# Layers 2 and 3 with the weight product moved ahead of the adjacency product, and the layer-2 products computed during the attention layer's last deferred batch

A Trainium2 kernel in Tile, reviewed for correctness before it was run.

## The reference

~~~python
import numpy as np
import jax
import jax.numpy as jnp
def _softmax(x, axis=-1):
    return jax.nn.softmax(x, axis=axis)
def _gelu(x):
    return jax.nn.gelu(x, approximate=True)
def _silu(x):
    return jax.nn.silu(x)
def _sigmoid(x):
    return jax.nn.sigmoid(x)
def _layernorm(x, axis=-1, eps=1e-5):
    m = jnp.mean(x, axis=axis, keepdims=True)
    v = jnp.var(x, axis=axis, keepdims=True)
    return (x - m) / jnp.sqrt(v + eps)
def _scatter_add(tgt, idx, src, axis=0):
    return tgt.at[idx].add(src)
def _segment_sum(src, seg, n):
    return jax.ops.segment_sum(src, seg, n)
kernel_name = 'mk_adj_resnorm_d4_adj_256_1f9602'
def setup_inputs(seed: int = 0):
    np.random.seed(seed)
    _w = jnp.asarray
    def _rec_inputs():
        import jax
        import jax.numpy as jnp
        _gk = jax.random.key(seed)
        x = -0.0002928 + 1 * jax.random.normal(jax.random.fold_in(_gk, 1), (4096, 256), jnp.float32)
        _a = jax.random.bernoulli(jax.random.fold_in(_gk, 2), 0.00390625, (4096, 4096))
        _a = jnp.logical_or(_a, jnp.swapaxes(_a, -1, -2))
        _a = jnp.logical_or(_a, jnp.eye(4096, dtype=bool))
        _af = _a.astype(jnp.float32)
        adj = _af
        return x, adj
    x, adj = _rec_inputs()
    def _L0_gnn_setup():
        import jax, jax.numpy as jnp
        import numpy as np
        N = 16384
        D_IN = 256
        D_OUT = 256
        EDGE_P = 0.002
        key = jax.random.key(seed)
        k1, k2, k3 = jax.random.split(key, 3)
        x = jax.random.normal(k1, (N, D_IN), dtype=jnp.float32)
        adj = (jax.random.uniform(k2, (N, N), dtype=jnp.float32) < EDGE_P).astype(jnp.float32)
        W = jax.random.normal(k3, (2 * D_IN, D_OUT), dtype=jnp.float32) * (1.0 / np.sqrt(2 * D_IN))
        b = jnp.zeros((D_OUT,), dtype=jnp.float32)
        return {'x': x, 'adj': adj, 'W': W, 'b': b}
    _L0_gnn_all = _L0_gnn_setup()
    _L0_gnn_in = {k: v for k, v in _L0_gnn_all.items() if k in ('W', 'b', )}
    del _L0_gnn_all
    def _L1_gnn_setup():
        import jax, jax.numpy as jnp
        import numpy as np
        D_IN = 256
        D_ATTN = 64
        STEPS = 2
        TOP_P = 0.9
        TAU = 1.0
        LN_EPS = 1e-05
        N_NODES = 8192
        def _top_p_attention(X, W1, W2, W3):
            q = X @ W1.T @ W2.T
            k = X @ W3.T
            logits = q @ k.T / TAU
            probs = jax.nn.softmax(logits, axis=-1)
            idx = jnp.argsort(-probs, axis=-1)
            sp = jnp.take_along_axis(probs, idx, axis=-1)
            cs = jnp.cumsum(sp, axis=-1)
            keep_sorted = cs - sp < TOP_P
            rows = jnp.arange(probs.shape[0])[:, None]
            mask = jnp.zeros(probs.shape, dtype=bool).at[rows, idx].set(keep_sorted)
            A = probs * mask
            return A / jnp.maximum(A.sum(-1, keepdims=True), 1e-12)
        key = jax.random.key(seed)
        ks = jax.random.split(key, 8)
        N, d, da, steps = (N_NODES, D_IN, D_ATTN, STEPS)
        X = jax.random.normal(ks[0], (N, d), dtype=jnp.float32)
        S = jax.random.uniform(ks[1], (N, N), dtype=jnp.float32)
        W1 = jax.random.normal(ks[2], (da, d), dtype=jnp.float32) / np.sqrt(d)
        W2 = jax.random.normal(ks[3], (da, da), dtype=jnp.float32) / np.sqrt(da)
        W3 = jax.random.normal(ks[4], (da, d), dtype=jnp.float32) / np.sqrt(d)
        U1 = jax.random.normal(ks[5], (steps, d, d), dtype=jnp.float32) / np.sqrt(d)
        U2 = jax.random.normal(ks[6], (steps, d, d), dtype=jnp.float32) / np.sqrt(d)
        ln_g = jnp.ones((d,), dtype=jnp.float32)
        ln_b = jnp.zeros((d,), dtype=jnp.float32)
        return {'X': X, 'S': S, 'W1': W1, 'W2': W2, 'W3': W3, 'U1': U1, 'U2': U2, 'ln_g': ln_g, 'ln_b': ln_b}
    _L1_gnn_all = _L1_gnn_setup()
    _L1_gnn_in = {k: v for k, v in _L1_gnn_all.items() if k in ('W1', 'W2', 'W3', 'U1', 'U2', 'ln_g', 'ln_b', )}
    del _L1_gnn_all
    def _L2_gnn_setup():
        import jax, jax.numpy as jnp
        import numpy as np
        N = 8192
        D = 256
        OUT = 256
        AVG_DEG = 32
        key = jax.random.key(seed)
        k1, k2, k3, k4, k5 = jax.random.split(key, 5)
        node_features = jax.random.normal(k1, (N, D), dtype=jnp.float32)
        edge_features = jax.random.normal(k2, (N, N), dtype=jnp.float32)
        u = jax.random.uniform(k3, (N, N), dtype=jnp.float32)
        adj = jnp.where(u < AVG_DEG / N, 1.0, 0.0).astype(jnp.float32)
        stdv = 1.0 / np.sqrt(OUT)
        weight = jax.random.uniform(k4, (2 * D + 1, OUT), minval=-stdv, maxval=stdv, dtype=jnp.float32)
        bias = jax.random.uniform(k5, (OUT,), minval=-stdv, maxval=stdv, dtype=jnp.float32)
        return {'node_features': node_features, 'edge_features': edge_features, 'adj': adj, 'weight': weight, 'bias': bias}
    _L2_gnn_all = _L2_gnn_setup()
    _L2_gnn_in = {k: v for k, v in _L2_gnn_all.items() if k in ('weight', 'bias', )}
    del _L2_gnn_all
    def _L3_gnn_setup():
        import jax, jax.numpy as jnp
        import numpy as np
        N = 8192
        IN_DIM = 256
        OUT_DIM = 256
        key = jax.random.key(seed)
        k1, k2, k3, k4 = jax.random.split(key, 4)
        x = jax.random.normal(k1, (N, IN_DIM), dtype=jnp.float32)
        adj = jax.random.uniform(k2, (N, N), dtype=jnp.float32)
        bound = 1.0 / np.sqrt(IN_DIM)
        W = jax.random.uniform(k3, (IN_DIM, OUT_DIM), dtype=jnp.float32, minval=-bound, maxval=bound)
        b = jax.random.uniform(k4, (OUT_DIM,), dtype=jnp.float32, minval=-bound, maxval=bound)
        return {'x': x, 'adj': adj, 'W': W, 'b': b}
    _L3_gnn_all = _L3_gnn_setup()
    _L3_gnn_in = {k: v for k, v in _L3_gnn_all.items() if k in ('W', 'b', )}
    del _L3_gnn_all
    return {
        "x": x,
        "adj": adj,
        "L0_gnn_W": _L0_gnn_in["W"],
        "L0_gnn_b": _L0_gnn_in["b"],
        "L1_gnn_W1": _L1_gnn_in["W1"],
        "L1_gnn_W2": _L1_gnn_in["W2"],
        "L1_gnn_W3": _L1_gnn_in["W3"],
        "L1_gnn_U1": _L1_gnn_in["U1"],
        "L1_gnn_U2": _L1_gnn_in["U2"],
        "L1_gnn_ln_g": _L1_gnn_in["ln_g"],
        "L1_gnn_ln_b": _L1_gnn_in["ln_b"],
        "L2_gnn_weight": _L2_gnn_in["weight"],
        "L2_gnn_bias": _L2_gnn_in["bias"],
        "L3_gnn_W": _L3_gnn_in["W"],
        "L3_gnn_b": _L3_gnn_in["b"],
    }
def reference(x, adj, L0_gnn_W, L0_gnn_b, L1_gnn_W1, L1_gnn_W2, L1_gnn_W3, L1_gnn_U1, L1_gnn_U2, L1_gnn_ln_g, L1_gnn_ln_b, L2_gnn_weight, L2_gnn_bias, L3_gnn_W, L3_gnn_b):
    import jax
    import jax.numpy as jnp
    def _L0_gnn_ref(x, adj, W, b):
        import jax, jax.numpy as jnp
        import numpy as np
        N = 16384
        D_IN = 256
        D_OUT = 256
        EDGE_P = 0.002
        deg = jnp.sum(adj, axis=1, keepdims=True)
        agg = adj @ x / jnp.maximum(deg, 1.0)
        h = jnp.concatenate([x, agg], axis=-1)
        return jax.nn.relu(h @ W + b)
    def _L1_gnn_ref(X, S, W1, W2, W3, U1, U2, ln_g, ln_b):
        import jax, jax.numpy as jnp
        import numpy as np
        D_IN = 256
        D_ATTN = 64
        STEPS = 2
        TOP_P = 0.9
        TAU = 1.0
        LN_EPS = 1e-05
        N_NODES = 8192
        def _top_p_attention(X, W1, W2, W3):
            q = X @ W1.T @ W2.T
            k = X @ W3.T
            logits = q @ k.T / TAU
            probs = jax.nn.softmax(logits, axis=-1)
            idx = jnp.argsort(-probs, axis=-1)
            sp = jnp.take_along_axis(probs, idx, axis=-1)
            cs = jnp.cumsum(sp, axis=-1)
            keep_sorted = cs - sp < TOP_P
            rows = jnp.arange(probs.shape[0])[:, None]
            mask = jnp.zeros(probs.shape, dtype=bool).at[rows, idx].set(keep_sorted)
            A = probs * mask
            return A / jnp.maximum(A.sum(-1, keepdims=True), 1e-12)
        N = X.shape[0]
        R = S + jnp.eye(N, dtype=X.dtype)
        R = R / R.sum(-1, keepdims=True)
        Z = jnp.zeros_like(X)
        Xf = X
        Xa = X
        for n in range(STEPS):
            A = _top_p_attention(Xa, W1, W2, W3)
            Xf = R @ Xf
            Xa = A @ Xa
            Z = Z + Xf @ U1[n].T + Xa @ U2[n].T
        h = X + Z
        mu = h.mean(-1, keepdims=True)
        var = jnp.mean((h - mu) ** 2, axis=-1, keepdims=True)
        return (h - mu) / jnp.sqrt(var + LN_EPS) * ln_g + ln_b
    def _L2_gnn_ref(node_features, edge_features, adj, weight, bias):
        import jax, jax.numpy as jnp
        import numpy as np
        N = 8192
        D = 256
        OUT = 256
        AVG_DEG = 32
        neighbor_node_features = adj @ node_features
        neighbor_edge_features = jnp.einsum('ij,ji->i', adj, edge_features)[:, None]
        support = jnp.concatenate((node_features, neighbor_node_features, neighbor_edge_features), axis=1)
        return support @ weight + bias
    def _L3_gnn_ref(x, adj, W, b):
        import jax, jax.numpy as jnp
        import numpy as np
        N = 8192
        IN_DIM = 256
        OUT_DIM = 256
        n = adj.shape[0]
        A_hat = adj + jnp.eye(n, dtype=adj.dtype)
        degree = A_hat.sum(axis=1)
        d_inv_sqrt = degree ** (-0.5)
        A_norm = A_hat * d_inv_sqrt[:, None] * d_inv_sqrt[None, :]
        out = A_norm @ x
        out = out @ W + b
        return jax.nn.relu(out)
    x = _layernorm(x + _L0_gnn_ref(x, adj, L0_gnn_W, L0_gnn_b), axis=-1)
    x = _layernorm(x + _L1_gnn_ref(x, adj, L1_gnn_W1, L1_gnn_W2, L1_gnn_W3, L1_gnn_U1, L1_gnn_U2, L1_gnn_ln_g, L1_gnn_ln_b), axis=-1)
    x = _layernorm(x + _L2_gnn_ref(x, adj, adj, L2_gnn_weight, L2_gnn_bias), axis=-1)
    x = _layernorm(x + _L3_gnn_ref(x, adj, L3_gnn_W, L3_gnn_b), axis=-1)
    return x
~~~

## The kernel before

This version passed the check below.

Parts that the change does not touch are left out, as marked.

~~~python
import math
from contextlib import ExitStack, nullcontext
import numpy as np
import concourse.bass as bass
import concourse.tile as tile
from concourse import mybir
from concourse.masks import make_identity
from concourse._compat import with_exitstack
F32 = mybir.dt.float32
I32 = mybir.dt.int32
U8 = mybir.dt.uint8
F32R = mybir.dt.float32r
AF = mybir.ActivationFunctionType
ALU = mybir.AluOpType
AX = mybir.AxisListType
PSUM = bass.MemoryType.PSUM
DRAM = bass.MemoryType.DRAM
P = 128
D = 256
DA = 64
STEPS = 2
TOP_P = 0.9
LN_EPS = 1e-5
UPPER = -4096
BITS_HI = 0x3F800001
ALL_BITS = 30
NG = 16
PROBES = 5
LATER = (1, 4)
KEPT = 16
MATCHES_LATER = 3
MATCHES = 1
PAD = 8 * MATCHES_LATER
AIM = 0.65
TINY = 1e-18
@with_exitstack
def gnn_stack(ctx, tc, x, adjt, adjn, w0, b0, w1, w2t, w3t, u1t, u2t, ln_g, ln_b, w2, b2, w3, b3, out):
    nc = tc.nc
    N = x.shape[0]
    NT = N // P
    LC = min(512, N)
    NLC = N // LC
    JP = min(8, NT)
    NJP = NT // JP
    J0 = min(4, NT)
    BITS_LO = int(np.array(0.09 / N, np.float32).view(np.int32))
    const = ctx.enter_context(tc.tile_pool(name="const", bufs=1))
    xpool = ctx.enter_context(tc.tile_pool(name="xpool", bufs=1))
    hpool = ctx.enter_context(tc.tile_pool(name="hpool", bufs=1))
    work = ctx.enter_context(tc.tile_pool(name="work", bufs=2))
    dram = ctx.enter_context(tc.tile_pool(name="dram", bufs=1, space=DRAM))
    ps_two = ctx.enter_context(tc.tile_pool(name="ps_two", bufs=1, space=PSUM))
    ps_acc = ctx.enter_context(tc.tile_pool(name="ps_acc", bufs=1, space=PSUM))
    ps_tr = ctx.enter_context(tc.tile_pool(name="ps_tr", bufs=2, space=PSUM))
    ps_lg = ctx.enter_context(tc.tile_pool(name="ps_lg", bufs=2, space=PSUM))
    mm_bank = ps_two.tile([P, 2, D], F32, name="mm_bank")
    acc_bank = ps_two.tile([P, 2, D], F32, name="acc_bank")
    turns = {"mm": 0, "acc": 0}
    def half(bank):
        turns[bank] ^= 1
        return (mm_bank if bank == "mm" else acc_bank)[:, turns[bank], :]
    def load_bcast(pool, src, name):
        t = pool.tile([P, src.shape[0]], F32, name=name)
        nc.scalar.dma_start(t, src[None, :].to_broadcast([P, src.shape[0]]))
        return t
    keys = ExitStack()
    kS = keys.enter_context(tc.tile_pool(name="keys", bufs=1)).tile([P, N], F32R, name="kS")
    ident = const.tile([P, P], F32, name="ident")
    make_identity(nc, ident)
    ones_col = const.tile([P, 1], F32, name="ones_col")
    nc.vector.memset(ones_col, 1.0)
    mhalf = const.tile([P, 1], F32, name="mhalf")
    nc.vector.memset(mhalf, -0.5)
    rs = const.tile([P, NT], F32, name="rs")
    dinv = const.tile([P, NT], F32, name="dinv")
    nef = const.tile([P, NT], F32, name="nef")
    wq_sb = const.tile([P, 2, 2 * DA], F32, name="wq_sb")
    w3t_sb = const.tile([P, 2, 2 * DA], F32, name="w3t_sb")
    x1_d = dram.tile([N, D], F32, name="x1_d")
    x1b_d = dram.tile([N, D], F32, name="x1b_d")
    x2_d = dram.tile([N + P, D], F32, name="x2_d")
    x3_d = dram.tile([N, D], F32, name="x3_d")
    xa_d = dram.tile([N + P, D], F32, name="xa_d")
    xf_d = dram.tile([N, D], F32, name="xf_d")
    list_d = [dram.tile([N + P, 1], I32, name=f"list{n}_d") for n in range(STEPS)]
    adj8_d = [dram.tile([P, NT, P], U8, name=f"adj8_{it}_d") for it in range(NT)]
    h_d = dram.tile([N + P, D], F32, name="h_d")
    k_d = dram.tile([N + P, P], F32, name="k_d")
    blank = const.tile([P, NT], I32, name="blank")
    nc.gpsimd.iota(blank, pattern=[[1, NT]], base=0, channel_multiplier=NT)
    nc.vector.tensor_scalar(blank, blank, P - 1, None, op0=ALU.bitwise_and)
    nc.vector.tensor_scalar(blank, blank, float(N), None, op0=ALU.add)
    for t in list_d:
        nc.sync.dma_start(t[:N, :].rearrange("(p k) o -> p (k o)", k=NT), blank)
    def rows(t, it):
        return t[it * P : (it + 1) * P, :]
    def all_rows(t):
        return t.rearrange("(t p) d -> p t d", p=P)
    def load_w(pool, src, name):
        t = pool.tile([P, src.shape[0] // P, src.shape[1]], F32, name=name)
        nc.scalar.dma_start(t, src.rearrange("(c p) o -> p c o", p=P))
        return t
    def adj_piece(pool, src, it, c, tag, jp=JP, bufs=4):
        t = pool.tile([P, jp, P], F32R, tag=tag, name=f"{tag}_{it}_{c}", bufs=bufs)
        nc.gpsimd.dma_start(t, src[it, :, c * jp : (c + 1) * jp, :])
        return t
    def split(up, dst, src):
        nc.vector.tensor_scalar(up, src.bitcast(I32), UPPER, None, op0=ALU.bitwise_and)
        nc.scalar.copy(dst[:, :, :D], up.bitcast(F32))
        nc.vector.tensor_sub(dst[:, :, D:], src, up.bitcast(F32))
    def load_halves(scratch, src, queue):
        xh = hpool.tile([P, NT, 2 * D], F32R, tag="H", name="xh")
        W = J0 * D
        for c in range(NT // J0):
            s = slice(c * J0, (c + 1) * J0)
            t, up = (scratch[:, k * W : (k + 1) * W].rearrange("p (j d) -> p j d", d=D) for k in (c % 2, 2 + c % 2))
            if queue is None:
                t = src[:, s, :]
            else:
                queue.dma_start(t, all_rows(src)[:, s, :])
            split(up.bitcast(I32), xh[:, s, :], t)
        return xh
    def adj_matmul(pool, acc, it, halves, jp, each=None):
        for c in range(NT // jp):
            a = adj_piece(pool, adjt, it, c, "adjt", jp)
            for j in range(jp):
                jt = c * jp + j
                nc.tensor.matmul(acc, a[:, j, :], halves(jt), start=(jt == 0), stop=(jt == NT - 1))
            if each is not None:
                each(c, a)
    def transposed(*srcs):
        n = 2 * len(srcs)
        ps = ps_tr.tile([P, 4, P], F32, tag="tr", name="tr")
        for s, src in enumerate(srcs):
            for c in range(2):
                nc.tensor.transpose(ps[:, 2 * s + c, :], src[:, c * P : (c + 1) * P], ident)
        t = work.tile([P, 4, P], F32, tag="xt", name="xt")
        turns["xt"] = nc.scalar.copy(t[:, :n, :], ps[:, :n, :])
        return t
    def ln_stats(t):
        st = work.tile([P, 6], F32, tag="bn6", name="bn6")
        nc.vector.bn_stats(st, t)
        mv = work.tile([P, 2], F32, tag="bn2", name="bn2")
        nc.vector.bn_aggr(mv, st)
        ve = work.tile([P, 1], F32, tag="ve", name="ve")
        nc.vector.tensor_scalar(ve, mv[:, 1:2], LN_EPS, None, op0=ALU.add)
        r = work.tile([P, 1], F32, tag="rstd", name="rstd")
        nc.gpsimd.tensor_tensor(r, ve, mhalf, op=ALU.pow)
        return mv, r
    def ln_apply(dst, t, stats):
        mv, r = stats
        nc.vector.tensor_scalar(dst, t, mv[:, 0:1], r, op0=ALU.subtract, op1=ALU.mult)
    def upper(ps):
        up = work.tile([P, P], I32, tag="upk", name="upk", bufs=1)
        nc.vector.tensor_scalar(up, ps.bitcast(I32), UPPER, None, op0=ALU.bitwise_and)
        return up.bitcast(F32)
    def make_keys(xt, dst):
        ps = ps_lg.tile([P, 512], F32, tag="lg", name="k_ps")
        for c in range(2):
            nc.tensor.matmul(ps[:, :P], w3t_sb[:, c, :], xt[:, c, :], start=(c == 0), stop=(c == 1))
        up = upper(ps[:, :P])
        nc.scalar.copy(dst[:DA, :], up[:DA, :])
        nc.vector.tensor_sub(dst[DA:, :], ps[DA:, :P], up[DA:, :])
    with tc.tile_pool(name="l0", bufs=1) as l0, tc.tile_pool(name="l0w", bufs=2) as l0w:
        x0h = load_halves(l0.tile([P, 4 * J0 * D], F32, name="scratch"), x, nc.scalar)
        w0_sb = load_w(l0, w0, "w0_sb")
        lb_sb = load_bcast(l0, ln_b, "lb_sb")
        b0_sb = load_bcast(l0, b0, "b0_sb")
        w1_sb = l0.tile([DA, D], F32, name="w1_sb")
        nc.scalar.dma_start(w1_sb, w1)
        w2t_sb = l0.tile([DA, DA], F32, name="w2t_sb")
        nc.scalar.dma_start(w2t_sb, w2t)
        for c in range(2):
            ps = half("mm")
            nc.tensor.matmul(ps[:, :DA], w1_sb[:, c * P : (c + 1) * P], w2t_sb, start=True, stop=True)
            for h in range(2):
                nc.scalar.copy(wq_sb[:, c, h * DA : (h + 1) * DA], ps[:, :DA])
        for h in range(2):
            nc.scalar.dma_start(w3t_sb[:, :, h * DA : (h + 1) * DA], w3t.rearrange("(c p) o -> p c o", p=P))
        x1 = xpool.tile([P, NT, D], F32, tag="X", name="x1")
        deg1 = l0.tile([P, NT], F32, name="deg1")
        def l0_main(it):
            acc = ps_acc.tile([P, 512], F32, tag=("acc", "nef")[it % 2], name="acc")
            W = J0 * P
            sums = l0w.tile([P, W], F32, tag="sums", name="sums")
            pieces = []
            def partial(c, a):
                pieces.append(a)
                a = a.bitcast(F32).rearrange("p j i -> p (j i)")
                for k in range(0, JP * P, W):
                    if c == 0 and k == W:
                        nc.vector.tensor_add(sums, a[:, :W], a[:, W : 2 * W])
                    elif c > 0:
                        nc.vector.tensor_add(sums, sums, a[:, k : k + W])
                if c + 1 == NJP:
                    for k in (W // 2, W // 4):
                        nc.vector.tensor_add(sums[:, :k], sums[:, :k], sums[:, k : 2 * k])
            adj_matmul(l0w, acc, it, lambda jt: x0h[:, jt, :], JP, partial)
            return acc, sums, pieces
        def l0_bytes(it, pieces):
            with tc.issue_after(turns["xt"].ins) if it > 0 else nullcontext():
                for c, a in enumerate(pieces):
                    a8 = l0w.tile([P, JP, P], U8, tag="a8", name="a8")
                    nc.scalar.copy(a8, a.bitcast(F32))
                    nc.sync.dma_start(adj8_d[it][:, c * JP : (c + 1) * JP, :], a8)
        def l0_degrees(it, sums):
            pd = half("acc")
            nc.tensor.matmul(pd[:, 0:1], sums[:, :P], ones_col, start=True, stop=True)
            deg = pd[:, 0:1]
            rd = work.tile([P, 1], F32, tag="rdeg", name="rdeg")
            nc.vector.tensor_scalar(rd, deg, 1.0, None, op0=ALU.max)
            nc.vector.reciprocal(rd, rd)
            d1 = deg1[:, it : it + 1]
            nc.vector.tensor_scalar(d1, deg, 1.0, None, op0=ALU.add)
            nc.vector.reciprocal(rs[:, it : it + 1], d1)
            return rd
        def l0_agg(acc, rd):
            agg = l0w.tile([P, D], F32, tag="agg", name="agg")
            nc.scalar.activation(agg, acc[:, :D], AF.Copy, scale=rd)
            nc.vector.scalar_tensor_tensor(agg, acc[:, D:], rd, agg, op0=ALU.mult, op1=ALU.add)
            return agg
        def l0_end(it, agg):
            xi = l0w.tile([P, D], F32, tag="x0i", name="x0i")
            nc.scalar.dma_start(xi, rows(x, it))
            xt = transposed(xi, agg)
            ps = half("mm")
            for c in range(4):
                nc.tensor.matmul(ps, xt[:, c, :], w0_sb[:, c, :], start=(c == 0), stop=(c == 3))
            t = l0w.tile([P, D], F32, tag="t", name="t")
# ... lines 230 to 232 left out
            x1b = l0w.tile([P, D], F32, tag="x1b", name="x1b")
# ... lines 234 to 253 left out
    with tc.tile_pool(name="l1", bufs=1, reuse_waits="tile") as l1:
        cur = {"late": False, "n": 0, "nef_done": False}
        FIRST = [[range(k * NT // 16, (k + 1) * NT // 16) for k in range(2)]]
        FIRST.append([range(5 * NT // 32, 8 * NT // 32), range(8 * NT // 32, 11 * NT // 32)])
        ones_sq = l1.tile([P, P], F32, name="ones_sq")
        nc.vector.memset(ones_sq, 1.0)
        before = l1.tile([P, P], F32, name="before")
        nc.gpsimd.affine_select(before, ones_sq, pattern=[[1, P]], compare_op=ALU.is_gt, fill=0.0, base=0,
                                channel_multiplier=-1)
        ident_r = l1.tile([P, P], F32R, name="ident_r")
        nc.vector.tensor_copy(ident_r, ident)
        upto = l1.tile([P, PAD], F32, name="upto")
        nc.gpsimd.iota(upto, pattern=[[1, PAD]], base=0, channel_multiplier=0, allow_small_or_imprecise_dtypes=True)
        spare = l1.tile([P, 1], F32, name="spare")
        nc.gpsimd.iota(spare, pattern=[[0, 1]], base=N, channel_multiplier=1, allow_small_or_imprecise_dtypes=True)
        spare0 = l1.tile([P, 1], F32, name="spare0")
        nc.vector.memset(spare0, 0.0)
        ids = l1.tile([P, NT], I32, name="ids")
        nc.gpsimd.iota(ids, pattern=[[P, NT]], base=0, channel_multiplier=1)
        slots_of = [l1.tile([P, NT], I32, name=f"slots{n}") for n in range(STEPS)]
        def load_u(n):
            for name, src in (("u1", u1t), ("u2", u2t)):
                t = l1.tile([P, 2, D], F32, tag=name, name=name)
                nc.scalar.dma_start(t, src[n].rearrange("(c p) o -> p c o", p=P))
                cur[name] = t
        def query(xi, xt=None):
# ... lines 280 to 285 left out
            q = [work.tile([P, P], F32R, tag=f"q{k}", name=f"q{k}", bufs=3) for k in range(2)]
# ... lines 287 to 289 left out
        def first_queries(src):
            qs = []
            for i in range(2):
                t = work.tile([P, D], F32, tag="h", name="xq")
# ... lines 294 to 296 left out
        def logits_chunk(l, q, c):
            s = slice(c * LC, (c + 1) * LC)
            pl = ps_lg.tile([P, 512], F32, tag="lg", name="lg")
# ... lines 300 to 305 left out
        def small(tag, w=1, dt=F32, bufs=2):
            if cur["late"]:
                return cur["lw"].tile([P, w], dt, tag=tag, name=f"{tag}_l", bufs=2 if w == 1 else 1)
            return work.tile([P, w], dt, tag=tag, name=tag, bufs=bufs)
        GW = max(N // NG, 8)
        ngr = N // GW
        def groups(src, dst, ngr=ngr):
            for g in range(ngr):
                nc.vector.max(dst[:, 8 * g : 8 * g + 8], src[:, g * GW : (g + 1) * GW])
        NQ = 4
        QW = N // NQ
        spare_row = l1.tile([P, 4 * QW], U8, name="spare_row")
# ... lines 318 to 384 left out
        def tops(st, rounds):
            cand = st["cand"]
            W = 8 * rounds
# ... lines 388 to 398 left out
        def pick(st, rounds):
            top, thr, base = st["top"], st["thr"], st["base"]
            W = 8 * rounds
# ... lines 402 to 487 left out
        def settle(st, loop=False):
# ... lines 489 to 495 left out
            M = 8 * (MATCHES if st["base"] is None else MATCHES_LATER)
# ... lines 497 to 512 left out
        def gather(st, k):
            st["G"][k] = g = cur["w"].tile([P, D], F32, tag="G", name="G", bufs=8)
            nc.gpsimd.indirect_dma_start(
                out=g, out_offset=None, in_=x1_d, in_offset=bass.IndirectOffsetOnAxis(ap=st["at"][:, k : k + 1], axis=0))
        GP = LC // P
        def neighbours(n, i, g, acc_r, pn, xf):
            if g % 2 == 0:
                cur["a8"] = cur["w"].tile([P, 2 * GP, P], U8, tag="adj8", name="adj8", bufs=3)
                nc.sync.dma_start(cur["a8"], adj8_d[i][:, g * GP : (g + 2) * GP, :])
            a = cur["w"].tile([P, GP, P], F32R, tag="adjq", name="adjq", bufs=2)
# ... lines 523 to 528 left out
            if pn is not None:
                if g % (NLC // 2) == 0:
                    cur["b8"] = cur["w"].tile([P, NT // 2, P], U8, tag="adjn8", name="adjn8", bufs=2)
                    nc.gpsimd.dma_start(cur["b8"], adjn[i, :, g * GP : g * GP + NT // 2, :])
                b = cur["w"].tile([P, GP, P], F32R, tag="adjn", name="adjn", bufs=2)
# ... lines 534 to 539 left out
        def r_acc(i):
            return ps_acc.tile([P, 512], F32, tag=("acc", "nef")[i % 2 if cur["nef_done"] else 0], name="acc_r", bufs=1)
        def r_end(i, acc_r, pn):
            xf_new = work.tile([P, D], F32, tag="xf_new", name="xf_new", bufs=1)
# ... lines 544 to 550 left out
        def r_product(n, i, xf):
            acc_r, pn = r_acc(i), None
            if n == 0:
                pn = ps_acc.tile([P, 512], F32, tag="nef", name="nef_ps", bufs=1)
# ... lines 555 to 557 left out
        def pieces(n, st, nxt, ops, rs_now=()):
            G = GP
            few = st is not None and sparse(st)
            if st is not None:
                e = st["e"]
                acc_a = half("acc")
                if "xf" not in st:
                    fetch(n, st)
            with_r = st is not None and len(rs_now) > 0
            if with_r:
                i, = rs_now
                acc_r, pn = r_acc(i), None
                if n == 0:
                    pn = ps_acc.tile([P, 512], F32, tag="nef", name="nef_ps", bufs=1)
            ats = {}
            def turn(g):
                ps = ps_tr.tile([P, 4, P], F32, tag="tr", name="at_ps")
                for j in range(G):
                    nc.tensor.transpose(ps[:, j, :], e[:, (g * G + j) * P : (g * G + j + 1) * P], ident)
                at = cur["w"].tile([P, G, P], F32, tag="at", name="at", bufs=2)
                ats[g] = at
                nc.scalar.copy(at[:, :G, :], ps[:, :G, :])
            if st is not None and not few:
                turn(0)
            for g in range(NLC):
                if nxt is not None:
                    logits_chunk(nxt["e"], nxt["q"], g)
                if few:
                    per = KEPT // NLC
                    for k in range(g * per, (g + 1) * per):
                        if k % 4 == 0:
                            dg = cur["w"].tile([P, 4, P], F32, tag="at", name="dg", bufs=2)
                            nc.vector.tensor_mul(dg, ident[:, None, :].to_broadcast([P, 4, P]),
                                                 st["w"][:, k : k + 4, None].to_broadcast([P, 4, P]))
                        nc.tensor.matmul(acc_a, dg[:, k % 4, :], st["G"][k], start=(k == 0), stop=(k == KEPT - 1))
                        if k + 8 < KEPT:
                            gather(st, k + 8)
                elif st is not None:
                    if g + 1 < NLC:
                        turn(g + 1)
                    for j in range(G):
                        jt = g * G + j
                        nc.tensor.matmul(acc_a, ats[g][:, j, :], cur["xa"][:, jt, :], start=(jt == 0),
                                         stop=(jt == NT - 1))
                if with_r:
                    neighbours(n, i, g, acc_r, pn, cur["xf"])
                for f in ops.get(g, ()):
                    f()
            if st is None:
                for i in rs_now:
                    r_product(n, i, cur["xf"])
            else:
                xa_new = work.tile([P, D], F32, tag="xa_new", name="xa_new", bufs=1)
                nc.scalar.activation(xa_new, acc_a, AF.Copy, scale=st["sc"])
                if n + 1 < STEPS:
                    put(xa_d, st, xa_new)
                st["xa"] = xa_new
            if with_r:
                r_end(i, acc_r, pn)
        def put(dst, st, t):
            if "to" in st:
                nc.gpsimd.indirect_dma_start(
                    out=dst, out_offset=bass.IndirectOffsetOnAxis(ap=st["to"][:, 0:1], axis=0), in_=t, in_offset=None)
            else:
                nc.sync.dma_start(rows(dst, st["tile"]), t)
        def fetch(n, st):
            i = st["tile"]
            for key, src in (("xf", xf_d), ("res", h_d if n else x1_d), ("x1", x1b_d)):
                if n == 0 and (key == "x1" or key == "res" and i is not None):
                    continue
                if i is None:
                    st[key] = gathered(src, st, key)
                else:
                    st[key] = work.tile([P, D], F32, tag=key, name=key, bufs=1)
                    nc.sync.dma_start(st[key], rows(src, i))
            if n == 0 and i is not None:
                st["res"] = cur["xa"][:, i, :]
        def gathered(src, st, tag):
            t = work.tile([P, D], F32, tag=tag, name=tag, bufs=1)
            nc.gpsimd.indirect_dma_start(
                out=t, out_offset=None, in_=src[:N, :], in_offset=bass.IndirectOffsetOnAxis(ap=st["from"][:, 0:1], axis=0))
            return t
        def mix(n, st):
            xt = transposed(st["xf"], st["xa"])
            ps = half("mm")
            for c in range(4):
                u = cur["u1" if c < 2 else "u2"]
                nc.tensor.matmul(ps, xt[:, c, :], u[:, c % 2, :], start=(c == 0), stop=(c == 3))
            h = work.tile([P, D], F32, tag="h", name="h")
            nc.vector.tensor_add(h, ps, st["res"])
            if n + 1 < STEPS:
                put(h_d, st, h)
                ps = half("mm")
                for c in range(2):
                    nc.tensor.matmul(ps[:, :P], xt[:, 2 + c, :], w3t_sb[:, c, :], start=(c == 0), stop=(c == 1))
                up = upper(ps[:, :P])
                kt = work.tile([P, P], F32, tag="kt", name="kt", bufs=1)
                nc.scalar.copy(kt[:, :DA], up[:, :DA])
                nc.vector.tensor_sub(kt[:, DA:], ps[:, DA:P], up[:, DA:])
                put(k_d, st, kt)
            return h
        def after(n, st):
            def s1():
                st["h"] = mix(n, st)
            def s2():
                h = st["h"]
                mv, r = ln_stats(h)
                nc.vector.scalar_tensor_tensor(h, h, mv[:, 0:1], cur["g"], op0=ALU.subtract, op1=ALU.mult)
                nc.vector.scalar_tensor_tensor(h, h, r, st["x1"], op0=ALU.mult, op1=ALU.add)
                ln_apply(h, h, ln_stats(h))
                put(x2_d, st, h)
            return [s1] if n + 1 < STEPS else [s1, s2]
        def take_rows(n, slots, e):
            st = {"tile": None, "e": logits_in(e)}
            st["to"] = to = small("to", 1, I32)
            nc.sync.dma_start(to, list_d[n][slots, :])
            st["from"] = fr = small("from", 1, I32)
            nc.vector.tensor_scalar(fr, to, float(N - 1), None, op0=ALU.min)
            return st, gathered(xa_d if n else x1_d, st, "xf_new")
        def all_logits(st, q):
            for c in range(NLC):
                logits_chunk(st["e"], q, c)
        def put_off(n, k, e, later):
            base = work.tile([P, 1], F32, tag="base", name="base", bufs=2)
            nc.vector.tensor_scalar(base, later["base"], float((k + 1) * P), None, op0=ALU.max)
            later["base"] = base
            st, xg = take_rows(n, slice(k * P, (k + 1) * P), e)
            yield
            q = query(xg)
# ... lines 687 to 703 left out
        def left_over(n, e, later):
            count = work.tile([P, 1], I32, tag="count_l", name="count_l", bufs=1)
            nc.vector.tensor_scalar(count, later["base"], float(P - 1 - LATER[n] * P), 0.0, op0=ALU.add, op1=ALU.max)
            nc.vector.tensor_scalar(count, count, P.bit_length() - 1, None, op0=ALU.arith_shift_right)
            v = nc.values_load(count[0:1, 0:1], min_val=0, max_val=NT - LATER[n])
            with tc.For_i(0, v, 1) as k:
# ... lines 710 to 715 left out
                for _ in settle(st, True):
                    pass
                pieces(n, st, None, {})
                for f in after(n, st):
                    f()
                cur["late"] = False
        def run_step(n, es):
            later = {"base": spare0}
            tiles = {}
            last = []
            jobs = []
            def advance(job):
                cur["late"] = True
                st = next(job["stages"], "end")
                cur["late"] = False
                if st == "end":
                    return True
                if st is not None:
                    job["st"] = st
                return False
            def finish(job, last):
                while not advance(job):
                    pass
                ops = {}
                for k, fs in enumerate(last):
                    ops[k + 1] = fs
                cur["late"] = True
                pieces(n, job["st"], None, ops)
                cur["late"] = False
                return [[f] for f in after(n, job["st"])]
            starts = {min((k + 1) * NT // LATER[n] - 1, NT - 2): k for k in range(LATER[n])}
            for i in range(-2, NT):
                st = tiles.pop(i, None)
                cd = tiles.get(i + 1)
                nxt = None
                if i + 2 < NT:
                    nxt = {"tile": i + 2, "q": cur["qs"].pop(0), "e": logits_in(es[i % 2]), "later": later, "G": {}}
                    tiles[i + 2] = nxt
                if i + 1 == NT:
                    for fs in last:
                        for f in fs:
                            f()
                    last = []
                    left_over(n, es[NT % 2], later)
                ops = {}
                def at(g, f, *args):
                    ops.setdefault(g, []).append(lambda: f(*args))
                for g, fs in zip((1, 2), last):
                    for f in fs:
                        at(g, f)
                if 0 < i + 2 < NT - 1:
                    turned = []
                    g = 1 if n else 6
                    at(g - 1, lambda i, turned: turned.append(transposed(cur["xa"][:, i + 3, :])), i, turned)
                    at(g, lambda turned: cur["qs"].append(query(None, turned[0])), turned)
                if cd is not None:
                    peak_groups(cd)
                    at(1, exp_rows, cd)
                for job in jobs:
                    at(1, advance, job)
                if cd is not None:
                    rounds = 8 if n else KEPT // 8
                    at(2, tops, cd, rounds)
# ... lines 779 to 783 left out
                    else:
                        at(5, lambda cd: [None for _ in settle(cd)], cd)
                for job in jobs:
                    if n and i + 1 == NT:
                        at(4, advance, job)
                    at(6, advance, job)
                if i + 1 == NT and n == 0:
                    cur["next"] = load_halves(es[1 - NT % 2], xf_d, nc.sync)
                if i < 0:
                    now = FIRST[n][i + 2]
                else:
                    now = [i + 2] if FIRST[n][1][-1] < i + 2 < NT else []
                pieces(n, st, nxt, ops, now)
                last = [[f] for f in after(n, st)] if st is not None else []
                if i in starts:
                    k = starts[i]
                    if len(jobs) > (i == NT - 2):
                        last = finish(jobs.pop(0), last)
                    e = es[NT % 2] if k + 1 == LATER[n] else es[2]
                    jobs.append({"stages": put_off(n, k, e, later)})
                    if i < NT - 2:
                        advance(jobs[-1])
            if n == 0:
                for fs in last:
                    for f in fs:
                        f()
                last = []
                cur["late"] = True
                fetch(n, jobs[0]["st"])
                cur["late"] = False
                cur["nef_done"] = True
                for i in range(FIRST[1][0][0]):
                    r_product(1, i, cur["next"])
            for job in jobs:
                last = finish(job, last)
            for fs in last:
                for f in fs:
                    f()
        for n in range(STEPS):
            cur["n"] = n
            with tc.tile_pool(name=f"step{n}", bufs=2, reuse_waits="tile") as cur["w"], \
                    tc.tile_pool(name=f"late{n}", bufs=1, reuse_waits="tile") as cur["lw"]:
                es = [cur["w"].tile([P, N + PAD], F32, tag=f"e{k}", name="e", bufs=1) for k in range(2 + n)]
                if n == 0:
                    cur["xa"] = x1
                    cur["qs"] = [query(x1[:, i, :]) for i in range(2)]
                    cur["xf"] = load_halves(es[1], x1, None)
                else:
                    cur["g"] = load_bcast(cur["lw"], ln_g, "g_sb")
                    cur["qs"] = first_queries(xa_d)
                    k_rows = es[1][:, :N].rearrange("p (t d) -> p t d", d=P)
                    for c in range(NLC):
                        s = slice(c * GP, (c + 1) * GP)
                        nc.sync.dma_start(k_rows[:, s, :], all_rows(k_d[:N, :])[:, s, :])
                        ps = ps_tr.tile([P, 4, P], F32, tag="tr", name="kt_ps")
                        for j in range(GP):
                            nc.tensor.transpose(ps[:, j, :], k_rows[:, c * GP + j, :], ident)
                        k = kS[:, c * LC : (c + 1) * LC].rearrange("p (j d) -> p j d", d=P)
                        (nc.vector.tensor_copy if c % 2 else nc.scalar.copy)(k, ps[:, :GP, :])
                    cur["xf"] = cur.pop("next")
                    cur["xa"] = xa = xpool.tile([P, NT, D], F32, tag="X", name="xa")
                    for c in range(NJP):
                        s = slice(c * JP, (c + 1) * JP)
                        nc.scalar.dma_start(xa[:, s, :], all_rows(xa_d[:N, :])[:, s, :])
                load_u(n)
                run_step(n, es)
    keys.close()
    with tc.tile_pool(name="l23", bufs=1, reuse_waits="tile") as l23:
        w2_sb = load_w(l23, w2[: 2 * D, :], "w2_sb")
        w2e_sb = load_bcast(l23, w2[2 * D, :], "w2e_sb")
        b2_sb = load_bcast(l23, b2, "b2_sb")
        w3_sb = load_w(l23, w3, "w3_sb")
        b3_sb = load_bcast(l23, b3, "b3_sb")
        x2h = load_halves(l23.tile([P, 4 * J0 * D], F32, name="scratch"), x2_d[:N, :], nc.sync)
        yh = [pool.tile([P, NT // 2, 2 * D], F32R, tag="X", name=f"yh{k}") for k, pool in enumerate((xpool, l23))]
        dinv2 = l23.tile([P, NT], F32, name="dinv2")
        nc.vector.tensor_mul(dinv2, dinv, dinv)
        def main(it, halves):
            acc = ps_acc.tile([P, 512], F32, tag=("acc", "nef")[it % 2], name="acc")
            adj_matmul(l23, acc, it, halves, JP)
            return acc
        def l2_end(it, acc):
            nn = l23.tile([P, D], F32, tag="agg", name="agg", bufs=2)
            nc.scalar.copy(nn, acc[:, :D])
            nc.vector.tensor_add(nn, nn, acc[:, D:])
            xi = l23.tile([P, D], F32, tag="res", name="x2i", bufs=2)
            nc.sync.dma_start(xi, rows(x2_d, it))
            xt = transposed(xi, nn)
            ps = half("mm")
            for c in range(4):
                nc.tensor.matmul(ps, xt[:, c, :], w2_sb[:, c, :], start=(c == 0), stop=(c == 3))
            nc.vector.tensor_add(xi, xi, b2_sb)
            t = l23.tile([P, D], F32, tag="t", name="t", bufs=2)
            nc.vector.scalar_tensor_tensor(t, w2e_sb, nef[:, it : it + 1], ps, op0=ALU.mult, op1=ALU.add)
            nc.vector.tensor_add(t, t, xi)
            x3 = l23.tile([P, D], F32, tag="h", name="x3", bufs=2)
            ln_apply(x3, t, ln_stats(t))
            nc.sync.dma_start(rows(x3_d, it), x3)
            y = l23.tile([P, 1, D], F32, tag="y", name="y", bufs=2)
            nc.vector.tensor_scalar(y[:, 0, :], x3, dinv[:, it : it + 1], None, op0=ALU.mult)
            up = l23.tile([P, 1, D], I32, tag="up", name="up", bufs=2)
            split(up, yh[2 * it // NT][:, it % (NT // 2), None, :], y)
        def l3_end(it, acc):
            x3 = l23.tile([P, D], F32, tag="res", name="x3i", bufs=2)
            nc.sync.dma_start(x3, rows(x3_d, it))
            a = l23.tile([P, D], F32, tag="agg", name="agg", bufs=2)
            nc.scalar.activation(a, acc[:, :D], AF.Copy, scale=dinv[:, it : it + 1])
            nc.vector.scalar_tensor_tensor(a, acc[:, D:], dinv[:, it : it + 1], a, op0=ALU.mult, op1=ALU.add)
            nc.vector.scalar_tensor_tensor(a, x3, dinv2[:, it : it + 1], a, op0=ALU.mult, op1=ALU.add)
            xt = transposed(a)
            ps = half("mm")
            for c in range(2):
                nc.tensor.matmul(ps, xt[:, c, :], w3_sb[:, c, :], start=(c == 0), stop=(c == 1))
            t = l23.tile([P, D], F32, tag="t", name="t", bufs=2)
            nc.vector.tensor_add(t, ps, b3_sb)
            nc.vector.scalar_tensor_tensor(t, t, 0.0, x3, op0=ALU.max, op1=ALU.add)
            o = l23.tile([P, D], F32, tag="h", name="o", bufs=2)
            ln_apply(o, t, ln_stats(t))
            nc.sync.dma_start(rows(out, it), o)
        for halves, end in ((lambda jt: x2h[:, jt, :], l2_end), (lambda jt: yh[2 * jt // NT][:, jt % (NT // 2), :], l3_end)):
            acc = None
            for it in range(NT):
                new = main(it, halves)
                if acc is not None:
                    end(it - 1, acc)
                acc = new
            end(NT - 1, acc)
def kernel(x, adj, L0_gnn_W, L0_gnn_b, L1_gnn_W1, L1_gnn_W2, L1_gnn_W3, L1_gnn_U1, L1_gnn_U2,
           L1_gnn_ln_g, L1_gnn_ln_b, L2_gnn_weight, L2_gnn_bias, L3_gnn_W, L3_gnn_b):
    import concourse.bacc as bacc
    from concourse.bass_utils import run_bass_kernel_spmd
    x = np.asarray(x)[::-1]
    adj = np.asarray(adj)[::-1, ::-1]
    n = adj.shape[0]
    blocks = adj.reshape(n // P, P, n // P, P)
    ins = {
# ... lines 920 to 930 left out
        "ln_b": L1_gnn_ln_b,
        "w2": L2_gnn_weight,
        "b2": L2_gnn_bias,
        "w3": L3_gnn_W,
# ... lines 935 to 938 left out
    for name, a in ins.items():
        a = np.ascontiguousarray(a)
        arrays[f"in_{name}"] = a
        args.append(nc.dram_tensor(f"in_{name}", a.shape, mybir.dt.from_np(a.dtype), kind="ExternalInput").ap())
    out = nc.dram_tensor("out", (n, D), F32, kind="ExternalOutput").ap()
    with tile.TileContext(nc) as tc:
        gnn_stack(tc, *args, out)
    r = run_bass_kernel_spmd(nc, [arrays], core_ids=[0])
    return r.results[0]["out"][::-1]
~~~

## The change

By associativity, layer 2 aggregates `x2 @ W2[D:2D]` and layer 3 aggregates `dinv * (x3 @ W3)`, so each row tile needs no transpose and weight product after its adjacency product. The products `[Z | U]` of `x2` with the two halves of layer 2's weight go to a new DRAM tensor, `zu_d`. They are computed tile by tile between the stages of the last deferred batch of step 1, in a logits buffer that is free by then, and that batch's own rows are scattered in afterwards. In the final section `l2_y` runs one tile behind `l2_end`, and `l3_end` needs only elementwise work.

~~~diff
--- before.py
+++ after.py
@@ -79,8 +79,9 @@
     x1_d = dram.tile([N, D], F32, name="x1_d")
     x1b_d = dram.tile([N, D], F32, name="x1b_d")
     x2_d = dram.tile([N + P, D], F32, name="x2_d")
     x3_d = dram.tile([N, D], F32, name="x3_d")
+    zu_d = dram.tile([N + P, 2 * D], F32, name="zu_d")
     xa_d = dram.tile([N + P, D], F32, name="xa_d")
     xf_d = dram.tile([N, D], F32, name="xf_d")
     list_d = [dram.tile([N + P, 1], I32, name=f"list{n}_d") for n in range(STEPS)]
     adj8_d = [dram.tile([P, NT, P], U8, name=f"adj8_{it}_d") for it in range(NT)]
@@ -107,18 +108,18 @@
     def split(up, dst, src):
         nc.vector.tensor_scalar(up, src.bitcast(I32), UPPER, None, op0=ALU.bitwise_and)
         nc.scalar.copy(dst[:, :, :D], up.bitcast(F32))
         nc.vector.tensor_sub(dst[:, :, D:], src, up.bitcast(F32))
-    def load_halves(scratch, src, queue):
+    def load_halves(scratch, src, queue, cols=slice(None)):
         xh = hpool.tile([P, NT, 2 * D], F32R, tag="H", name="xh")
         W = J0 * D
         for c in range(NT // J0):
             s = slice(c * J0, (c + 1) * J0)
             t, up = (scratch[:, k * W : (k + 1) * W].rearrange("p (j d) -> p j d", d=D) for k in (c % 2, 2 + c % 2))
             if queue is None:
                 t = src[:, s, :]
             else:
-                queue.dma_start(t, all_rows(src)[:, s, :])
+                queue.dma_start(t, all_rows(src)[:, s, cols])
             split(up.bitcast(I32), xh[:, s, :], t)
         return xh
     def adj_matmul(pool, acc, it, halves, jp, each=None):
         for c in range(NT // jp):
@@ -665,9 +666,32 @@
                 nc.vector.scalar_tensor_tensor(h, h, mv[:, 0:1], cur["g"], op0=ALU.subtract, op1=ALU.mult)
                 nc.vector.scalar_tensor_tensor(h, h, r, st["x1"], op0=ALU.mult, op1=ALU.add)
                 ln_apply(h, h, ln_stats(h))
                 put(x2_d, st, h)
+                if "z" in cur:
+                    put(zu_d, st, zu(h))
             return [s1] if n + 1 < STEPS else [s1, s2]
+        def z_room(e):
+            w = e[:, : 4 * D].rearrange("p (c o) -> p c o", c=2)
+            for k in range(2):
+                nc.sync.dma_start(w[:, :, k * D : (k + 1) * D],
+                                  w2[(1 - k) * D : (2 - k) * D, :].rearrange("(c p) o -> p c o", p=P))
+            cur["z"] = {"w": w, "x": e[:, 4 * D : 8 * D].rearrange("p (k o) -> p k o", o=D),
+                        "out": e[:, 8 * D : 16 * D].rearrange("p (k o) -> p k o", o=2 * D), "n": 0}
+        def zu(x):
+            z = cur["z"]
+            xt = transposed(x)
+            ps = mm_bank.rearrange("p h o -> p (h o)")
+            for c in range(2):
+                nc.tensor.matmul(ps, xt[:, c, :], z["w"][:, c, :], start=(c == 0), stop=(c == 1))
+            out = z["out"][:, z["n"] % 4, :]
+            z["n"] += 1
+            nc.scalar.copy(out, ps)
+            return out
+        def zu_tile(i):
+            x = cur["z"]["x"][:, i % 4, :]
+            nc.sync.dma_start(x, rows(x2_d, i))
+            nc.sync.dma_start(rows(zu_d, i), zu(x))
         def take_rows(n, slots, e):
             st = {"tile": None, "e": logits_in(e)}
             st["to"] = to = small("to", 1, I32)
             nc.sync.dma_start(to, list_d[n][slots, :])
@@ -732,11 +756,15 @@
                     return True
                 if st is not None:
                     job["st"] = st
                 return False
-            def finish(job, last):
+            def finish(job, last, todo=()):
                 while not advance(job):
-                    pass
+                    for i in todo[:3]:
+                        zu_tile(i)
+                    todo = todo[3:]
+                for i in todo:
+                    zu_tile(i)
                 ops = {}
                 for k, fs in enumerate(last):
                     ops[k + 1] = fs
                 cur["late"] = True
@@ -813,10 +841,18 @@
                 cur["late"] = False
                 cur["nef_done"] = True
                 for i in range(FIRST[1][0][0]):
                     r_product(1, i, cur["next"])
-            for job in jobs:
-                last = finish(job, last)
+            for k, job in enumerate(jobs):
+                todo = []
+                if n > 0 and k + 1 == len(jobs):
+                    for fs in last:
+                        for f in fs:
+                            f()
+                    last = []
+                    z_room(es[1 - NT % 2])
+                    todo = list(range(NT))
+                last = finish(job, last, todo)
             for fs in last:
                 for f in fs:
                     f()
         for n in range(STEPS):
@@ -848,17 +884,16 @@
                 load_u(n)
                 run_step(n, es)
     keys.close()
     with tc.tile_pool(name="l23", bufs=1, reuse_waits="tile") as l23:
-        w2_sb = load_w(l23, w2[: 2 * D, :], "w2_sb")
+        zh = load_halves(l23.tile([P, 4 * J0 * D], F32, name="scratch"), zu_d[:N, :], nc.sync, slice(0, D))
         w2e_sb = load_bcast(l23, w2[2 * D, :], "w2e_sb")
         b2_sb = load_bcast(l23, b2, "b2_sb")
         w3_sb = load_w(l23, w3, "w3_sb")
         b3_sb = load_bcast(l23, b3, "b3_sb")
-        x2h = load_halves(l23.tile([P, 4 * J0 * D], F32, name="scratch"), x2_d[:N, :], nc.sync)
         yh = [pool.tile([P, NT // 2, 2 * D], F32R, tag="X", name=f"yh{k}") for k, pool in enumerate((xpool, l23))]
-        dinv2 = l23.tile([P, NT], F32, name="dinv2")
-        nc.vector.tensor_mul(dinv2, dinv, dinv)
+        def y_halves(jt):
+            return yh[2 * jt // NT][:, jt % (NT // 2), :]
         def main(it, halves):
             acc = ps_acc.tile([P, 512], F32, tag=("acc", "nef")[it % 2], name="acc")
             adj_matmul(l23, acc, it, halves, JP)
             return acc
@@ -867,48 +902,58 @@
             nc.scalar.copy(nn, acc[:, :D])
             nc.vector.tensor_add(nn, nn, acc[:, D:])
             xi = l23.tile([P, D], F32, tag="res", name="x2i", bufs=2)
             nc.sync.dma_start(xi, rows(x2_d, it))
-            xt = transposed(xi, nn)
-            ps = half("mm")
-            for c in range(4):
-                nc.tensor.matmul(ps, xt[:, c, :], w2_sb[:, c, :], start=(c == 0), stop=(c == 3))
+            u = l23.tile([P, D], F32, tag="u", name="u", bufs=2)
+            nc.sync.dma_start(u, rows(zu_d, it)[:, D:])
             nc.vector.tensor_add(xi, xi, b2_sb)
+            nc.vector.tensor_add(u, u, xi)
             t = l23.tile([P, D], F32, tag="t", name="t", bufs=2)
-            nc.vector.scalar_tensor_tensor(t, w2e_sb, nef[:, it : it + 1], ps, op0=ALU.mult, op1=ALU.add)
-            nc.vector.tensor_add(t, t, xi)
-            x3 = l23.tile([P, D], F32, tag="h", name="x3", bufs=2)
+            nc.vector.scalar_tensor_tensor(t, w2e_sb, nef[:, it : it + 1], nn, op0=ALU.mult, op1=ALU.add)
+            nc.vector.tensor_add(t, t, u)
+            x3 = l23.tile([P, D], F32, tag="h", name="x3", bufs=3)
             ln_apply(x3, t, ln_stats(t))
             nc.sync.dma_start(rows(x3_d, it), x3)
+            return x3
+        def l2_y(it, x3):
+            xt = transposed(x3)
+            ps = half("mm")
+            for c in range(2):
+                nc.tensor.matmul(ps, xt[:, c, :], w3_sb[:, c, :], start=(c == 0), stop=(c == 1))
             y = l23.tile([P, 1, D], F32, tag="y", name="y", bufs=2)
-            nc.vector.tensor_scalar(y[:, 0, :], x3, dinv[:, it : it + 1], None, op0=ALU.mult)
+            nc.scalar.activation(y[:, 0, :], ps, AF.Copy, scale=dinv[:, it : it + 1])
             up = l23.tile([P, 1, D], I32, tag="up", name="up", bufs=2)
-            split(up, yh[2 * it // NT][:, it % (NT // 2), None, :], y)
+            split(up, y_halves(it)[:, None, :], y)
         def l3_end(it, acc):
             x3 = l23.tile([P, D], F32, tag="res", name="x3i", bufs=2)
             nc.sync.dma_start(x3, rows(x3_d, it))
             a = l23.tile([P, D], F32, tag="agg", name="agg", bufs=2)
-            nc.scalar.activation(a, acc[:, :D], AF.Copy, scale=dinv[:, it : it + 1])
-            nc.vector.scalar_tensor_tensor(a, acc[:, D:], dinv[:, it : it + 1], a, op0=ALU.mult, op1=ALU.add)
-            nc.vector.scalar_tensor_tensor(a, x3, dinv2[:, it : it + 1], a, op0=ALU.mult, op1=ALU.add)
-            xt = transposed(a)
-            ps = half("mm")
-            for c in range(2):
-                nc.tensor.matmul(ps, xt[:, c, :], w3_sb[:, c, :], start=(c == 0), stop=(c == 1))
-            t = l23.tile([P, D], F32, tag="t", name="t", bufs=2)
-            nc.vector.tensor_add(t, ps, b3_sb)
-            nc.vector.scalar_tensor_tensor(t, t, 0.0, x3, op0=ALU.max, op1=ALU.add)
-            o = l23.tile([P, D], F32, tag="h", name="o", bufs=2)
-            ln_apply(o, t, ln_stats(t))
+            d = dinv[:, it : it + 1]
+            nc.scalar.activation(a, acc[:, :D], AF.Copy, scale=d)
+            own = y_halves(it).bitcast(F32)
+            for part in (own[:, :D], own[:, D:], acc[:, D:]):
+                nc.vector.scalar_tensor_tensor(a, part, d, a, op0=ALU.mult, op1=ALU.add)
+            nc.vector.tensor_add(a, a, b3_sb)
+            nc.vector.scalar_tensor_tensor(a, a, 0.0, x3, op0=ALU.max, op1=ALU.add)
+            o = l23.tile([P, D], F32, tag="h", name="o", bufs=3)
+            ln_apply(o, a, ln_stats(a))
             nc.sync.dma_start(rows(out, it), o)
-        for halves, end in ((lambda jt: x2h[:, jt, :], l2_end), (lambda jt: yh[2 * jt // NT][:, jt % (NT // 2), :], l3_end)):
-            acc = None
-            for it in range(NT):
-                new = main(it, halves)
-                if acc is not None:
-                    end(it - 1, acc)
-                acc = new
-            end(NT - 1, acc)
+        done = []
+        for it in range(NT):
+            acc = main(it, lambda jt: zh[:, jt, :])
+            if it > 1:
+                l2_y(it - 2, done.pop(0))
+            if it > 0:
+                done.append(l2_end(it - 1, last))
+            last = acc
+        l2_y(NT - 2, done.pop(0))
+        l2_y(NT - 1, l2_end(NT - 1, last))
+        for it in range(NT):
+            acc = main(it, y_halves)
+            if it > 0:
+                l3_end(it - 1, last)
+            last = acc
+        l3_end(NT - 1, last)
 def kernel(x, adj, L0_gnn_W, L0_gnn_b, L1_gnn_W1, L1_gnn_W2, L1_gnn_W3, L1_gnn_U1, L1_gnn_U2,
            L1_gnn_ln_g, L1_gnn_ln_b, L2_gnn_weight, L2_gnn_bias, L3_gnn_W, L3_gnn_b):
     import concourse.bacc as bacc
     from concourse.bass_utils import run_bass_kernel_spmd
~~~

## The check

The check is the build for the chip, then a run in the instruction-level simulator with its race detector on. The run must end, and the outputs must be finite and agree with the reference within bounds. The ways it can end:

A. it passes
B. a data race: two accesses to the same memory (SBUF, PSUM or DRAM) that nothing orders, a PSUM bank conflict among them
C. a semaphore race: a wait that different increments can meet, or an increment or clear that is not ordered with a wait and can change what the wait sees
D. deadlock or hang: instructions wait on each other for ever, whether the build finds the cycle, the simulator stops, or the run times out
E. NaN or inf turns up in an output or on the way
F. wrong values: finite, but they differ from the reference by more than the check allows
G. a read of memory that was never written or still holds another tile's data, or an access out of bounds
H. the build refuses the kernel: no space, an operand or instruction that the hardware rules do not allow, or a check of the builder such as low-precision accumulation
I. the chip stops the program with an error

## The review, before the run

**Is `es[1]` free for `z_room`?** In step 1, tile `i+2` takes `es[i % 2]`, so tile 31 sits in `es[1]`. Its transposes are traced in `pieces` at i = 31. `starts` is {7:0, 15:1, 23:2, 30:3}. At i = 30, `len(jobs) > (i == NT - 2)` is 1 > 1, so jobs 2 and 3 survive the loop. Job 2 has `es[2]`; job 3 and `left_over` have `es[0]`. `z_room(es[1 - NT % 2])` takes `es[1]` and is traced after all of its readers. The regions are 4D of weights, 4D for four x slots and 8D for four out slots: 16D = 4096 of 4120 columns. Slot reuse modulo 4 is ordinary tracked WAR inside one live tile.

**Are the `x2_d` rows complete when `zu_tile` reads them?** Tile 31's `after` runs as ops 1 and 2 in job 2's `pieces`. Job 2's own `after` is flushed before `z_room`. `left_over` and jobs 0 and 1 come earlier. Only job 3's rows are provisional. They are finite values from the tile pass, and `put(zu_d, st, zu(h))` overwrites them later. That scatter names all of `zu_d`, so it is ordered after the 32 row stores, as `x2_d` already is. Blank slots point to rows N..N+127, and `zu_d` has N + P rows.

**`"z" in cur`.** The test runs when `s2` is traced. Only job 3's `s2` comes after `z_room`, so neither the `For_i` body nor job 2 takes the branch. `finish` emits any remaining `todo`, so all 32 tiles are covered however many stages are left.

**PSUM.** `zu` writes all of `mm_bank`, 512 fp32 or exactly one bank. The Trainium skill's TensorE page allows 512 moving columns for every dtype. Each `zu` is a closed start/stop group followed by `nc.scalar.copy(out, ps)`, and bank tracking orders it against users of the halves. The least trusted place is here: a stage of `put_off` or `settle` holding a `half("mm")` result across a yield would now lose it. The visible users all evacuate at once; the omitted lines cannot be checked.

**Weights and layout.** k = 0 loads `w2[D:2D]` into columns 0..D (Z) and k = 1 loads `w2[0:D]` (U). `load_halves(..., slice(0, D))` takes Z; `rows(zu_d, it)[:, D:]` takes U. These agree.

**Layer 2 algebra.** t = nef·w2e + adj·Z + U + x2 + b2, which matches the reference.

**Layer 3 algebra.** y = dinv·(x3 W3), and `own` hi + lo supplies the identity term. `l3_end` gives d·(adj·y + y) + b3, then relu, then + x3. This is correct. The hi/lo split keeps the earlier precision.

**Loop skew.** `l2_y(it-2)` pops before `l2_end(it-1)` appends. The tail handles tiles 30 and 31, so every `yh` slot is written before layer 3. Tag "h" has three buffers for at most two live `x3`. `acc` alternates between two tags, and acc(it-2) is consumed at trip it-1, before trip it reuses its tag.

**Space.** `l23` drops 4 KiB of `w2_sb` and `dinv2`, and gains 2 KiB for "u" and 1 KiB for "h". Step 1 gains no SBUF tile.

**Slots.** `zu` needs only "xt" and "tr", with two buffers each. `yh[0]` waits for `xa` and `zh` for the old "H" tile; both have their last reader inside step 1.

**API forms.** `y_halves(it)[:, None, :]`, `.bitcast(F32)` on an F32R operand and `.rearrange` directly on a tile all have precedents in the passing version. The scatter source is a two-dimensional [P, 512] slice.

**PSUM engine conflicts.** In `l3_end` the ACT read of `acc[:, :D]` and the DVE read of `acc[:, D:]` are chained through `a`.

A 0.80, B 0.03, C 0.01, D 0.04, E 0.02, F 0.04, G 0.02, H 0.03, I 0.01

Forecast: A

## The result

The version produced NaN or inf.

~~~text
NonfiniteError: x2_d_103 has 3328 nan elements, 10.15625%
~~~

## The repair

A later version passed the same check. Against the failing version:

~~~diff
--- before.py
+++ after.py
@@ -229,18 +229,20 @@
                 nc.tensor.matmul(ps, xt[:, c, :], w0_sb[:, c, :], start=(c == 0), stop=(c == 3))
             t = l0w.tile([P, D], F32, tag="t", name="t")
             nc.vector.tensor_add(t, ps, b0_sb)
             nc.vector.scalar_tensor_tensor(t, t, 0.0, xi, op0=ALU.max, op1=ALU.add)
             ln_apply(x1[:, it, :], t, ln_stats(t))
             x1b = l0w.tile([P, D], F32, tag="x1b", name="x1b")
             nc.vector.tensor_add(x1b, x1[:, it, :], lb_sb)
             nc.sync.dma_start(rows(x1_d, it), x1[:, it, :])
             nc.sync.dma_start(rows(x1b_d, it), x1b)
+            if it == NT - 1:
+                nc.sync.dma_start(rows(x2_d, it), x1[:, it, :])
         def l0_keys(it):
             make_keys(transposed(x1[:, it, :]), kS[:, it * P : (it + 1) * P])
         acc = None
         for it in range(NT + 1):
             if it >= 1:
                 agg = l0_agg(acc, l0_degrees(it - 1, sums))
             if it < NT:
                 acc, sums, adj_pieces = l0_main(it)
             if it >= 3:
~~~

## Why

The message gives the size of the access: 3328 elements are 10.15625% of 32768, which is 128 × 256. That is one [P, D] tile of `x2_d`, the shape that `zu_tile` loads with `nc.sync.dma_start(x, rows(x2_d, i))`. And 3328 / 256 is 13, which fits 13 whole rows that nothing had written. The simulator fills such memory with NaN.

The repair fixes which tile it is. Its only lines store `x1` into `rows(x2_d, it)` when `it == NT - 1`, so the tile is the last one, 31.

In code order, at i = 31 `left_over` is traced before `pieces` of tile 31. The `after` stages of tile 31, which end in `put(x2_d, st, h)`, come later still, as `ops` of job 2's `finish`. Then job 2's own `after` is flushed, `z_room` runs, and `finish` of job 3 emits the `zu_tile` loads. Job 3's scatter into `x2_d` follows after all of them.

So every row of tile 31 would be present if the tile's store covered all 128 rows. The evidence excludes that. If a full store came before the load, no row would be missing, and the repair's early store would be wholly overwritten and change nothing. The code order puts the store first; had it come after the load, every row that `left_over` had not stored would be NaN, and 13 would mean that it had stored 115. The store of tile 31 therefore leaves out some rows.

The visible order explains why it must. `left_over` may already have finished rows of tile 31, since rows from slot 512 on are its work. A full store traced after it would put provisional values over those results. `put` has the needed form: when `"to" in st`, it scatters by an index list, and the buffers have `P` spare rows past N. The line that gives tile 31 such a list is not among the printed ones, so this step is inferred.

The 13 rows would then get their first write from job 3's scatter, after `zu_tile` has read the tile. In the printed lines the earlier version read `x2_d` only in the last section, when every batch had been stored. The change moved the read ahead of the last writer. The tiles below 31 needed no repair, so their rows were written by then.

The repair's two lines run in layer 0. They give all 128 rows of tile 31 a finite value long before step 1; later stores replace the ones that matter. The products of the 13 placeholder rows in `zu_d` are wrong for a time. Then `put(zu_d, st, zu(h))` for job 3 scatters the right ones over them, and `x2_d` gets its rows from `put(x2_d, st, h)`. Rows finished in `left_over` are in `x2_d` before `zu_tile` reads. So the lines cure the fault: no placeholder survives into the result, and no undefined value enters the transpose. Nothing else differs between the two versions.

The evidence does not show whether NaN would also have reached other rows through `transposed(x)`, because the run stopped at the load.

## On a chip

Probably harmless on many runs: the 13 rows would hold whatever bytes the DRAM held, and by the code their products are overwritten by job 3's scatter. If those bytes decode to NaN or inf, the Trainium skill's TensorE page, which gives the PE transpose as `out = in.T @ identity`, leaves it possible that they spread to the tile's other rows of `zu_d`, most of which nothing rewrites. Whether the array spreads them is shown by nothing above.

## The review in hindsight

The step that went wrong is "Only job 3's rows are provisional. They are finite values from the tile pass". It assumed, without a line to show it, that tile 31's pass stores all 128 rows into `x2_d`. The review had the trace order right (tile 31's `after` in job 2's `pieces`, `left_over` earlier), but used it only to say that the stores came before the load.

The same order shows the doubt. `left_over` ends with `for f in after(n, st):`, so it may store final rows of tile 31. A full-row store of tile 31 traced after it would destroy them, yet the earlier version passed. Together with the scatter branch `if "to" in st:` in `put`, that points to a store with rows withheld, whose first writer is a later batch. Where the list is set is left out above, so certainty was not to be had. But the claim "finite" should have been an open suspicion, with far more than 0.02 each on E and G.

The review put its least trust in `mm_bank`, which the runs give no reason to doubt.

## What to carry to other kernels

When a change moves a read of a DRAM buffer ahead of some of its writers, find the first writer of every row, not just the last one of each tile. A value that is thrown away later must still have been written before it is loaded. Where a store can be a scatter by an index list, do not count it as covering its tile. If an earlier pass may already have stored final rows of that tile, the later store either leaves those rows out or overwrites them; find out which.
